# A change to a kernel

A Trainium2 kernel in Tile. Each change is traced through the code before it is run; then its result is given, and at the end why.

## The inputs

From the reference program:

~~~python
kernel_name = 'mk_decoder_postln_d2_seqx_r8_83b1b7'
~~~

The reference program's inputs, by name, type and shape:

~~~text
x: float32 [8, 128, 512]
ctx_4096: float32 [8, 128, 512]
L0_attn_Wq: float32 [512, 512]
L0_attn_bq: float32 [512]
L0_attn_Wk: float32 [512, 512]
L0_attn_bk: float32 [512]
L0_attn_Wv: float32 [512, 512]
L0_attn_bv: float32 [512]
L0_attn_Wo: float32 [512, 512]
L0_attn_bo: float32 [512]
L0_ffn_base_W: float32 [512, 512]
L0_ffn_gate_W: float32 [28, 512]
L0_ffn_lora_A: float32 [28, 8, 512]
L0_ffn_lora_B: float32 [28, 512, 8]
L1_attn_Wqkv: float32 [1536, 512]
L1_attn_q_ln_w: float32 [512]
L1_attn_q_ln_b: float32 [512]
L1_attn_k_ln_w: float32 [512]
L1_attn_k_ln_b: float32 [512]
L1_attn_Wout: float32 [512, 512]
L1_xattn_Wq: float32 [1536, 512]
L1_xattn_Wk: float32 [384, 512]
L1_xattn_Wv: float32 [384, 512]
L1_xattn_Wo: float32 [512, 1536]
L1_ffn_A: float32 [8, 16, 512]
L1_ffn_B: float32 [8, 512, 16]
L1_ffn_Wr: float32 [8, 512]
L1_ffn_br: float32 [8]
~~~

## The kernel

This version passes the check below. Parts that the changes do not touch are left out, as marked.

~~~python
import math
from contextlib import ExitStack
import numpy as np
import concourse.bass as bass
import concourse.tile as tile
from concourse import mybir
from concourse.masks import make_identity
from concourse._compat import with_exitstack
F32 = mybir.dt.float32
AF = mybir.ActivationFunctionType
ALU = mybir.AluOpType
AX = mybir.AxisListType
PSUM = bass.MemoryType.PSUM
P = 128
B, S, D = 8, 128, 512
NC = D // P
H, HD = 32, 16
E0, R0 = 28, 8
XH, KV, XD = 16, 4, 96
G = XH // KV
H1, R1 = 8, 16
TOPK = int(2 * math.log(S))
EPS = 1e-5
SCALE = 1.0 / math.sqrt(HD)
BIG = -1e30
C_CAUSAL, C_REL, C_HEAD = 0, P, 2 * P
N_MASK = 2 * P + 2
T_A, T_AS, T_IA, T_IB = 0, P, 2 * P, 3 * P
T_W, T_V, T_VS, T_JA, T_JB = 4 * P, 6 * P, 8 * P, 10 * P, 12 * P
N_DFT = 14 * P
def bc(ap, shape):
    return ap.to_broadcast(shape)
@with_exitstack
def decoder(ctx: ExitStack, tc: tile.TileContext, a: dict, out: bass.AP):
    nc = tc.nc
    glob = ctx.enter_context(tc.tile_pool(name="glob", bufs=1))
    xp = ctx.enter_context(tc.tile_pool(name="xp", bufs=10))
# ... lines 38 to 50 stand in the diff
        n = src.shape[1]
        nc.sync.dma_start(t[:, :n], src)
        return t
    def weight4(key):
        return weight(key).rearrange("p (c o) -> p c o", c=NC)
    ident = glob.tile([P, P], F32, tag="ident", name="ident")
    make_identity(nc, ident)
    neghalf = glob.tile([P, 1], F32, tag="neghalf", name="neghalf")
    nc.gpsimd.memset(neghalf, -0.5)
    masks = glob.tile([P, N_MASK], F32, tag="masks", name="masks")
    vecs = glob.tile([P, 2, NC], F32, tag="vecs", name="vecs")
    wf1 = glob.tile([P, NC * (H1 + H1 * R1) + D], F32, tag="wf1", name="wf1")
    br_bc = glob.tile([P, H1], F32, tag="br_bc", name="br_bc")
    causal = masks[:, C_CAUSAL : C_CAUSAL + P]
    rel = masks[:, C_REL : C_REL + P]
    pair = masks[:, C_HEAD : C_HEAD + 2]
    def mm_acc(ps, pairs):
        n = len(pairs)
        for i, (l, r) in enumerate(pairs):
            nc.tensor.matmul(ps, lhsT=l, rhs=r, start=(i == 0), stop=(i == n - 1))
    def normalize(dst, src, name):
        st = sm.tile([P, 6], F32, tag="bnst", name=f"st_{name}")
        nc.vector.bn_stats(st, src)
        mv = sm.tile([P, 2], F32, tag="bnmv", name=f"mv_{name}")
        nc.vector.bn_aggr(mv, st)
        ve = sm.tile([P, 1], F32, tag="ve", name=f"ve_{name}")
        nc.vector.tensor_scalar(ve, mv[:, 1:2], EPS, None, ALU.add)
        rs = sm.tile([P, 1], F32, tag="rs", name=f"rs_{name}")
        nc.gpsimd.tensor_tensor(rs, ve, neghalf, ALU.pow)
        nc.vector.tensor_scalar(dst, src, mv[:, 0:1], rs, ALU.subtract, ALU.mult)
    def add_norm(x_old, ps, name):
        r = xp.tile([P, D], F32, tag="x", name=f"x_{name}")
        nc.vector.tensor_tensor(r, ps, x_old, ALU.add)
        normalize(r, r, name)
        return r
    def transposed(src, n, width, dst, name, engines):
        for i0 in range(0, n, 4):
            k = min(4, n - i0)
            pt = bank(f"pt_{name}_{i0}")
            for i in range(k):
                nc.tensor.transpose(
                    pt[:width, i * P : (i + 1) * P],
                    src[:, (i0 + i) * width : (i0 + i + 1) * width],
                    ident,
                )
            o = dst[:, i0 : i0 + k, :]
            s = pt[:width, : k * P].rearrange("w (k t) -> w k t", k=k)
            if engines[(i0 // 4) % len(engines)] == "v":
                nc.vector.tensor_copy(o, s)
            else:
                nc.scalar.copy(o, s)
    def padded(v):
        return v[:, :, 0:3:2, :]
    class Heads16:
        def __init__(self, pool, units, bias, o_dst, name):
            self.pool, self.units, self.o_dst, self.name = pool, units, o_dst, name
            s = [banks(f"s_{name}_{i}") for i in range(2)]
            for u, (qT, kbd, _) in enumerate(units):
                for r in range(4):
                    rows = slice(32 * r, 32 * r + 32)
                    nc.tensor.matmul(
                        s[r // 2][:, r % 2, u * 256 : (u + 1) * 256],
                        lhsT=qT[rows, :], rhs=kbd[rows], start=True, stop=True,
                    )
            self.e = pool.tile([P, 16, P], F32, tag="e", name=f"e_{name}", bufs=2)
            self.m = sm.tile([P, 16], F32, tag="m", name=f"m_{name}")
            self.su = sm.tile([P, 16], F32, tag="su_a", name=f"su_{name}")
            for i in range(2):
                h = slice(8 * i, 8 * i + 8)
                bias(self.e[:, h, :], s[i], 2 * i)
                nc.vector.tensor_reduce(self.m[:, h], self.e[:, h, :], AX.X, ALU.max, negate=True)
        def exps(self, half):
            for i in range(8 * half, 8 * half + 8):
                nc.scalar.activation(
                    self.e[:, i, :], self.e[:, i, :], AF.Exp,
# ... lines 126 to 132 stand in the diff
            self.rb = self.pool.tile([P, 2, 8, HD], F32, tag="rb", name=f"rb_{self.name}", bufs=2)
            nc.gpsimd.tensor_copy(
                self.rb.rearrange("p u (r x) d -> p u r x d", r=4),
                bc(rc.rearrange("p (r u x) -> p u r x", r=4, u=2).unsqueeze(4), [P, 2, 4, 2, HD]),
            )
        def out(self):
            o = bank(f"o_{self.name}")
            for u, (_, _, v) in enumerate(self.units):
                for x in range(2):
                    for r in range(4):
                        nc.tensor.matmul(
                            o[32 * r : 32 * r + 32, u * P : (u + 1) * P],
                            lhsT=v[:, 48 * r + 16 * x : 48 * r + 16 * x + 32],
                            rhs=self.pT[:, 4 * r + 2 * u + x, :], start=(x == 0), stop=(x == 1),
                        )
            for u in range(2):
                nc.tensor.transpose(
                    o[:, (2 + u) * P : (3 + u) * P], self.rb[:, u].rearrange("p h d -> p (h d)"), ident
                )
            o4 = o.rearrange("p (x u q) -> p x u q", x=2, u=2)
# ... lines 153 to 198 stand in the diff
        late.extend(rest)
        while len(late) > lag:
# ... lines 201 to 212 stand in the diff
                return t, [lambda f=f: nc.sync.dma_start(t[:, f], a[key][:, f]) for f in range(NC)]
            def tokens(p):
                t = ap.tile([P, NC, 2 * P], F32, tag="xT", name=f"xT0_{p}")
                nc.sync.dma_start(t, a["xT"][:, p])
                return t
            nc.sync.dma_start(vecs, a["vecs"])
            wq, wq_parts = by_columns("L0_Wq")
            wk, wk_parts = by_columns("L0_Wk")
            wq_parts[0]()
            xts = [tokens(0)]
            wk_parts[0]()
            nc.sync.dma_start(masks, a["masks"])
            wv = weight4("L0_Wv")
# ... lines 226 to 229 left out
            xts.append(tokens(1))
            wo = weight4("L0_Wo")
            for b in range(B):
                xs[b] = xp.tile([P, D], F32, tag="x", name=f"x_in_{b}")
                nc.sync.dma_start(xs[b], a["x"][b])
            nc.sync.dma_start(dft, a["dft"])
            for b in range(B):
                ct = l0.tile([P, D], F32, tag=f"ct{b}", name=f"ct_{b}")
                nc.sync.dma_start(ct, a["ctx"][b])
                cts.append(ct)
# ... lines 240 to 243 left out
            nc.sync.dma_start(wf1, a["F1"])
            nc.sync.dma_start(br_bc, a["F1_br"].partition_broadcast(P))
            vs = []
            def new_values(p):
                v = ap.tile([P, 2, H // 2, 3, HD], F32, tag="v", name=f"v0_{p}")
                nc.gpsimd.memset(v[:, :, :, 1, :].rearrange("p j a d -> p (j a) d"), 0.0)
                vs.append(v)
            def values(p, j):
                pv = bank(f"pv0_{p}_{j}")
                mm_acc(pv, [(xts[p][:, c, j * P : (j + 1) * P], wv[:, c, :]) for c in range(NC)])
                by_head = lambda t: t.rearrange("p (a x d) -> p a x d", x=2, d=HD)
                nc.vector.tensor_tensor(padded(vs[p][:, j]), by_head(pv), by_head(bqkv[:, 0, :]), ALU.add)
            def queries_keys(p, f):
                pqk = bank(f"pqk0_{p}_{f}")
                mm_acc(pqk[:, : 2 * P], [(wq[:, f, c, :], xts[p][:, c, :]) for c in range(NC)])
                qT = ap.tile([P, 2 * P], F32, tag="qT", name=f"qT0_{p}_{f}")
                nc.scalar.activation(qT, pqk[:, : 2 * P], AF.Identity, bias=bq4[:, f : f + 1], scale=SCALE)
                mm_acc(pqk[:, 2 * P :], [(wk[:, f, c, :], xts[p][:, c, :]) for c in range(NC)])
                kbd = ap.tile([P, 2, 2 * P], F32, tag="kbd", name=f"kbd0_{p}_{f}")
# ... lines 263 to 275 left out
            def projection(b, oT):
                po = bank(f"po0_{b}")
                mm_acc(po, [(oT[:, b % 2, c, :], wo[:, c, :]) for c in range(NC)])
                nc.gpsimd.tensor_tensor(xs[b], xs[b], bqkv[:, 1, :], ALU.add)
                xs[b] = add_norm(xs[b], po, f"a0_{b}")
            nc.vector.tensor_scalar(bq4, vecs[:, 0, :], SCALE, None, ALU.mult)
            NP = B // 2
            steps = [(p, f) for p in range(NP) for f in range(NC)]
            oTs = []
            prev = None
            qk = queries_keys(0, 0)
            new_values(0)
            values(0, 0)
            for n, (p, f) in enumerate(steps):
                if f == 0:
                    oTs.append(ap.tile([P, 2, NC, P], F32, tag="oT", name=f"oT0_{p}"))
                qT, kbd = qk
                units = []
                for j in range(2):
                    toks = slice(j * P, (j + 1) * P)
                    v = vs[p][:, j].rearrange("p a x d -> p (a x d)")[:, f * 192 : (f + 1) * 192]
                    units.append((qT[:, toks], kbd[:, :, toks], v))
                now = Heads16(ap, units, causal_bias, oTs[p][:, :, f, :], f"a0_{p}_{f}")
                now.exps(0)
                if n + 1 < len(steps):
                    qk = queries_keys(*steps[n + 1])
                if prev:
                    prev.turn()
                now.exps(1)
                if f == 0:
                    values(p, 1)
                    if p + 2 < NP:
                        xts.append(tokens(p + 2))
                elif f == NC - 1:
                    if p + 1 < NP:
                        new_values(p + 1)
                        values(p + 1, 0)
                elif p:
                    projection(2 * p - 3 + f, oTs[p - 1])
                if prev:
                    prev.out()
                prev = now
            prev.turn()
            prev.out()
            for j in range(2):
                projection(B - 2 + j, oTs[NP - 1])
# ... lines 322 to 329 stand in the diff
                nc.tensor.matmul(pa, lhsT=dft[:, T_A : T_A + P], rhs=x, start=True, stop=True)
                xa = cp.tile([P, D], F32, tag="xa", name=f"xa_{b}")
                nc.scalar.copy(xa, pa)
                pb = banks(f"pb_{b}")
                for i, t0 in enumerate((T_A, T_AS)):
                    nc.tensor.matmul(pb[:, i, :], lhsT=dft[:, t0 : t0 + P], rhs=ct, start=True, stop=True)
                pr = cp.tile([P, 2, D], F32, tag="pr", name=f"pr_{b}")
                nc.vector.tensor_tensor(pr, pb, bc(xa.unsqueeze(1), [P, 2, D]), ALU.mult)
                pc = bank(f"pc_{b}")
                for i in range(NC):
                    cols = slice(i * P, (i + 1) * P)
                    mm_acc(pc[:, cols], [(pr[:, 0, cols], dft[:, T_IA : T_IA + P]), (pr[:, 1, cols], dft[:, T_IB : T_IB + P])])
                co = cp.tile([P, NC, P], F32, tag="co", name=f"co_{b}")
                nc.scalar.copy(co.rearrange("p c t -> p (c t)"), pc)
                top = sm.tile([P, NC, 8], F32, tag="top", name=f"top_{b}")
                nxt = sm.tile([P, NC, 8], F32, tag="nxt", name=f"nxt_{b}")
                wk1 = cp.tile([P, NC, P], F32, tag="wk1", name=f"wk1_{b}")
                wk2 = cp.tile([P, NC, P], F32, tag="wk2", name=f"wk2_{b}")
                for i in range(NC):
                    nc.vector.max(top[:, i, :], co[:, i, :])
                    nc.vector.match_replace(wk1[:, i, :], top[:, i, :], co[:, i, :], BIG)
                    nc.vector.max(nxt[:, i, :], wk1[:, i, :])
                nc.vector.memset(nxt[:, :, TOPK - 8 :], BIG)
                for i in range(NC):
                    nc.vector.match_replace(wk2[:, i, :], nxt[:, i, :], wk1[:, i, :], BIG)
                ex = cp.tile([P, NC, P], F32, tag="ex", name=f"ex_{b}", bufs=3)
                nc.gpsimd.tensor_tensor(ex, co, bc(top[:, :, 0:1], [P, NC, P]), ALU.subtract)
                nc.scalar.activation(ex, ex, AF.Exp)
                nc.vector.scalar_tensor_tensor(ex, wk2, BIG, ex, ALU.is_equal, ALU.mult)
                su = sm.tile([P, NC], F32, tag="su", name=f"su_{b}")
                nc.vector.tensor_reduce(su, ex, AX.X, ALU.add)
                rc = sm.tile([P, NC], F32, tag="rcw", name=f"rcw_{b}")
                nc.vector.reciprocal(rc, su)
                nc.gpsimd.tensor_tensor(ex, ex, bc(rc.unsqueeze(2), [P, NC, P]), ALU.mult)
                return ex
            def shifted_sum(b, ex):
                x, ct = xs[b], cts[b]
                wT = cp.tile([P, NC, P], F32, tag="wT", name=f"wT_{b}")
                transposed(ex.rearrange("p c t -> p (c t)"), NC, P, wT, f"wT_{b}", "a")
                pw = banks(f"pw_{b}")
# ... lines 370 to 374 left out
                wf = cp.tile([P, 2, D], F32, tag="wf", name=f"wf_{b}")
                nc.scalar.copy(wf, pw)
                terms = []
                for n, (t0, j0) in enumerate(((T_V, T_JA), (T_VS, T_JB))):
                    pv = banks(f"pvf_{b}_{n}")
                    for i in range(2):
                        nc.tensor.matmul(
                            pv[:, i, :], lhsT=dft[:, t0 + i * P : t0 + (i + 1) * P], rhs=ct, start=True, stop=True
                        )
                    vw = cp.tile([P, 2, D], F32, tag=f"vw{n}", name=f"vw_{b}_{n}")
                    nc.vector.tensor_tensor(vw, pv, wf, ALU.mult)
                    terms += [(dft[:, j0 + i * P : j0 + (i + 1) * P], vw[:, i, :]) for i in range(2)]
                po = bank(f"poc_{b}")
                mm_acc(po, terms)
                xs[b] = add_norm(x, po, f"c0_{b}")
            for b in range(B):
                ex = weights_of_shifts(b)
# ... lines 392 to 398 stand in the diff
        nc.gpsimd.tensor_scalar(alibi[:, h, :], rel, slope, None, ALU.mult)
    lnv = kp.tile([P, 4, D], F32, tag="lnv", name="lnv")
    nc.sync.dma_start(lnv, a["L1_ln"].partition_broadcast(P))
# ... lines 402 to 409 stand in the diff
            xT = fp.tile([P, NC, P], F32, tag="xT", name=f"xTf0_{b}")
            transposed(xs[b], NC, P, xT, f"xTf0_{b}", "a")
            pg = banks(f"pg_{b}")[:, 0, :]
            mm_acc(pg[:, :NG], [(xT[:, c, :], wga[:, c, :]) for c in range(NC)])
            lg = fp.tile([P, E0 + 6], F32, tag="lg", name=f"lg_{b}")
            nc.gpsimd.memset(lg[:, E0:], BIG)
            nc.scalar.copy(lg[:, :E0], pg[:, :E0])
            top = sm.tile([P, 8], F32, tag="topg", name=f"topg_{b}")
            nc.vector.max(top, lg)
            two = sm.tile([P, 8], F32, tag="two", name=f"two_{b}")
            nc.gpsimd.memset(two[:, 2:8], BIG)
            nc.vector.tensor_copy(two[:, 0:2], top[:, 0:2])
            lr = fp.tile([P, E0 + 6], F32, tag="lr", name=f"lr_{b}")
            nc.vector.match_replace(lr, two, lg, BIG)
            gx = fp.tile([P, E0], F32, tag="gx", name=f"gx_{b}")
            nc.vector.tensor_scalar(gx, lg[:, :E0], top[:, 0:1], None, ALU.subtract)
            nc.scalar.activation(gx, gx, AF.Exp)
            nc.vector.scalar_tensor_tensor(gx, lr[:, :E0], BIG, gx, ALU.is_equal, ALU.mult)
            su = sm.tile([P, 1], F32, tag="sug", name=f"sug_{b}")
            nc.vector.tensor_reduce(su, gx, AX.X, ALU.add)
            rc = sm.tile([P, 1], F32, tag="rcg", name=f"rcg_{b}")
            nc.vector.reciprocal(rc, su)
            nc.vector.tensor_scalar(gx, gx, rc, 16.0 / R0, ALU.mult, ALU.mult)
            hs = fp.tile([P, E0, R0], F32, tag="hs", name=f"hs_{b}")
            nc.vector.tensor_tensor(
                hs, pg[:, E0:NG].rearrange("p (e r) -> p e r", e=E0), bc(gx.unsqueeze(2), [P, E0, R0]), ALU.mult
            )
            return xT, hs
        def projection(b, xT, hs):
            hT = fp.tile([HG, 2, P], F32, tag="hT", name=f"hT_{b}")
            transposed(hs.rearrange("p e r -> p (e r)"), 2, HG, hT, f"hT_{b}", "a")
            po = bank(f"pof0_{b}")
            mm_acc(
                po,
                [(xT[:, c, :], wbase[:, c, :]) for c in range(NC)] + [(hT[:, j, :], wlb[:, j, :]) for j in range(2)],
            )
            xs[b] = add_norm(xs[b], po, f"f0_{b}")
        for b in range(B):
            r = routed(b)
# ... lines 449 to 456 stand in the diff
            return xT
        def queries_keys(b, xT):
            qk = []
            for i, (n, w) in enumerate((("q", w1q), ("k", w1k))):
                pq = bank(f"p{n}1_{b}")
                mm_acc(pq, [(xT[:, c, :], w[:, c, :]) for c in range(NC)])
                q = ap.tile([P, D], F32, tag=n, name=f"{n}1_{b}")
                nc.vector.tensor_scalar(q, pq, 8.0, -8.0, ALU.min, ALU.max)
                normalize(q, q, f"{n}1_{b}")
                nc.gpsimd.tensor_tensor(q, q, lnv[:, 2 * i, :], ALU.mult)
                nc.gpsimd.tensor_tensor(q, q, lnv[:, 2 * i + 1, :], ALU.add)
                qk.append(q)
            return qk
        def values(b, xT):
            pv = bank(f"pv1_{b}")
            mm_acc(pv, [(xT[:, c, :], w1v[:, c, :]) for c in range(NC)])
            v = ap.tile([P, H // 2, 3, HD], F32, tag="v", name=f"v1_{b}")
            nc.gpsimd.memset(v[:, :, 1, :], 0.0)
            nc.vector.tensor_scalar(padded(v), pv.rearrange("p (a x d) -> p a x d", x=2, d=HD), 8.0, -8.0, ALU.min, ALU.max)
            return v.rearrange("p a x d -> p (a x d)")
        def turned_both(b, q, k):
            qT = ap.tile([P, NC, P], F32, tag="qT", name=f"qT1_{b}")
            transposed(q, NC, P, qT, f"qT1_{b}", "a")
            pt = bank(f"pTk1_{b}")
            for c in range(NC):
                nc.tensor.transpose(pt[:, c * P : (c + 1) * P], k[:, c * P : (c + 1) * P], ident)
            kbd = ap.tile([P, 2, D], F32, tag="kbd", name=f"kbd1_{b}")
            nc.vector.tensor_tensor(kbd, bc(pt.unsqueeze(1), [P, 2, D]), bc(pair.unsqueeze(2), [P, 2, D]), ALU.mult)
            return qT, kbd
        def projection(b, oT):
            po = bank(f"po1_{b}")
            mm_acc(po, [(oT[:, c, :], w1o[:, c, :]) for c in range(NC)])
            xs[b] = add_norm(xs[b], po, f"a1_{b}")
        def alibi_bias(f):
            def bias(e, s, r0):
                heads = alibi[:, 8 * f : 8 * f + 16, :].rearrange("p (u r x) k -> p r u (x k)", u=2, r=4)
                nc.vector.tensor_tensor(
                    e.rearrange("p (r u x) k -> p r u (x k)", r=2, u=2),
                    s.rearrange("p r (u y) -> p r u y", u=2),
                    heads[:, r0 : r0 + 2],
                    ALU.add,
                )
            return bias
        xT = turned_tokens(0)
        qk = turned_both(0, *queries_keys(0, xT))
        v = values(0, xT)
        xT = turned_tokens(1)
        prev = oT_before = None
        for b in range(B):
            qT, kbd = qk
            v_now = v
            oT = ap.tile([P, NC, P], F32, tag="oT", name=f"oT1_{b}")
            for f in (0, 2):
                units = []
                for i in (f, f + 1):
                    feats = slice(i * P, (i + 1) * P)
                    units.append((qT[:, i, :], kbd[:, :, feats], v_now[:, i * 192 : (i + 1) * 192]))
                now = Heads16(ap, units, alibi_bias(f), oT[:, f : f + 2, :], f"a1_{b}_{f}")
                now.exps(0)
                if b + 1 < B:
                    if f == 0:
                        raw = queries_keys(b + 1, xT)
                    else:
                        qk = turned_both(b + 1, *raw)
                        v = values(b + 1, xT)
                if prev:
                    prev.turn()
                now.exps(1)
                if f == 2:
                    if b:
                        projection(b - 1, oT_before)
                    if b + 2 < B:
                        xT = turned_tokens(b + 2)
                if prev:
                    prev.out()
                prev = now
            oT_before = oT
        prev.turn()
        prev.out()
# ... lines 536 to 627 stand in the diff
                    for g in range(KV):
                        nc.tensor.matmul(
                            po[32 * g : 32 * g + 32, :],
# ... lines 631 to 640 stand in the diff
                po,
                [
                    (oT[:, i % NS, i // NS * P : (i // NS + 1) * P], wos[i // 4][:, i % 4, :])
                    for i in range(NX)
# ... lines 645 to 681 stand in the diff
            m = sm.tile([P, 1], F32, tag="m1", name=f"m1_{b}")
            nc.vector.tensor_reduce(m, lg, AX.X, ALU.max)
            nc.vector.tensor_scalar(lg, lg, m, None, ALU.subtract)
            nc.scalar.activation(lg, lg, AF.Exp)
            su = sm.tile([P, 1], F32, tag="su1", name=f"su1_{b}")
            nc.vector.tensor_reduce(su, lg, AX.X, ALU.add)
            rc = sm.tile([P, 1], F32, tag="rc1", name=f"rc1_{b}")
            nc.vector.reciprocal(rc, su)
            nc.vector.tensor_scalar(lg, lg, rc, H1 * 32.0 / R1, ALU.mult, ALU.mult)
            ls = fp.tile([P, H1, R1], F32, tag="ls", name=f"ls_{b}")
            nc.vector.tensor_tensor(
# ... lines 693 to 709 stand in the diff
    t[:, C_CAUSAL : C_CAUSAL + P] = np.where(k <= q, 0.0, BIG)
    t[:, C_REL : C_REL + P] = np.where(k <= q, k - q, -1e32)
    t[:, C_HEAD : C_HEAD + 2] = (np.arange(P)[:, None] // HD) % 2 == np.arange(2)
    return t
def _slots(n, chunk):
    f = np.concatenate([64 * chunk + np.arange(64)] * 2)
    cos = np.arange(P) < 64
    last = np.zeros(P, bool)
    if chunk == 0:
        f[64], cos[64], last[64] = n // 2, True, True
    return f, cos, last
def _analysis(n, chunk, length, swapped):
    f, cos, last = _slots(n, chunk)
    w = 2 * np.pi * ((np.arange(length)[:, None] * f) % n) / n
    t = np.where(cos != swapped, np.cos(w), np.sin(w))
    return np.where(last & swapped, 0.0, t)
def _synthesis(n, chunk, crossed, sign):
    f, cos, last = _slots(n, chunk)
    w = 2 * np.pi * ((f[:, None] * np.arange(P)) % n) / n
    c = np.where((f == 0) | last, 1.0, 2.0)[:, None] / n
    t = c * (np.sin(w) * np.where(cos, sign, -sign)[:, None] if crossed else np.cos(w))
    return np.where(last[:, None], 0.0, t) if crossed else t
def _dft_table():
# ... lines 733 to 737 left out
    for c in range(2):
        i = slice(c * P, (c + 1) * P)
# ... lines 740 to 749 left out
def _layouts(i):
    x, c = i["x"], i["ctx_4096"]
    xT = x.reshape(B // 2, 2 * P, NC, P).transpose(3, 0, 2, 1)
    cT = c.reshape(B // 2, 2 * S, NC, P).transpose(3, 0, 2, 1)
    wqkv = i["L1_attn_Wqkv"]
    cols = lambda v: v.reshape(NC, P).T
# ... lines 756 to 791 left out
    NS = XD // 32
# ... lines 793 to 813 left out
~~~

## The check

Each version is built for the chip and then run in the instruction-level simulator with its race detector on. The run must end, and the outputs must be finite and agree with the reference within bounds. A version can fail by a data race, a semaphore race, a deadlock, NaN or inf, wrong values, a read of memory that it has not written, or a refusal by the build. The simulator fills memory that was never written with NaN and refuses most reads of bytes that still belong to an earlier tile. Tile gives a tile its slot at its first write; tiles of one tag take their slots in the order in which the code first writes them, while other ready work may be reordered; a deadlock over slots is found when the kernel is built. The race detector takes semaphore waits and drains, with what follows from them, as order. Queue order serves between TensorE's matmuls and transposes, except in the row-tile case below; on another engine it does not order a compute instruction's write after an earlier compute instruction's read, whatever the distance. It also counts as data races, when nothing orders them, two engines on one PSUM bank and 32-partition quadrant, reads included; two matmuls from different row tiles of one tiling mode into one bank and quadrant; and two Pool instructions in which different Q7 cores both read or both write the same 16 partitions, the cores being counted from each operand's start partition. A wait on an engine's compute instruction covers its earlier compute instructions. Most reads of SBUF or PSUM bytes last written under another tensor's name are refused, padding included.

## Change 1, to the kernel above

~~~diff
--- before.py
+++ after.py
@@ -38,13 +38,13 @@
     wp = ctx.enter_context(tc.tile_pool(name="wp", bufs=8))
     sm = ctx.enter_context(tc.tile_pool(name="sm", bufs=4))
     ps1 = ctx.enter_context(tc.tile_pool(name="ps1", bufs=4, space=PSUM))
-    wide = []
-    def stage_banks(stage, **kw):
-        return tc.tile_pool(name=f"ps_{stage}", space=PSUM, reuse_waits="tile", **kw)
+    ps2 = ctx.enter_context(tc.tile_pool(name="ps2", bufs=2, space=PSUM))
+    def stage(name, bufs):
+        return tc.tile_pool(name=name, bufs=bufs, reuse_waits="tile")
     def bank(name):
         return ps1.tile([P, 512], F32, tag="ps1", name=name)
     def banks(name):
-        return wide[-1].tile([P, 2, 512], F32, tag="ps2", name=name)
+        return ps2.tile([P, 2, 512], F32, tag="ps2", name=name)
     def weight(key):
         src = a[key]
         t = wp.tile([P, 2048], F32, tag="w", name=f"w_{key}")
@@ -126,7 +126,7 @@
                     bias=self.m[:, i : i + 1], accum_out=self.su[:, i : i + 1],
                 )
         def turn(self):
-            self.pT = self.pool.tile([P, 16, P], F32, tag="pT", name=f"pT_{self.name}", bufs=2)
+            self.pT = self.pool.tile([P, 16, P], F32, tag="pT", name=f"pT_{self.name}", bufs=1)
             transposed(self.e.rearrange("p h k -> p (h k)"), 16, P, self.pT, self.name, "va")
             rc = sm.tile([P, 16], F32, tag="rc", name=f"rc_{self.name}")
             nc.vector.reciprocal(rc, self.su)
@@ -153,46 +153,6 @@
             rT = self.pool.tile([P, 2, P], F32, tag="rT", name=f"rT_{self.name}")
             nc.scalar.copy(rT, o4[:, 1])
             nc.vector.tensor_tensor(self.o_dst, o4[:, 0], rT, ALU.mult)
-    def heads16(pool, units, bias, o_dst, name, flip):
-        s = wide[-1].tile([P, 4, 512], F32, tag="s4", name=f"s_{name}")
-        for u, (qT, kbd, _) in enumerate(units):
-            for r in range(4):
-                rows = slice(32 * r, 32 * r + 32)
-                nc.tensor.matmul(
-                    s[:, r, u * 256 : (u + 1) * 256], lhsT=qT[rows, :], rhs=kbd[rows], start=True, stop=True
-                )
-        e = pool.tile([P, 16, P], F32, tag="e", name=f"e_{name}", bufs=2)
-        m = sm.tile([P, 16], F32, tag="m", name=f"m_{name}")
-        su = sm.tile([P, 16], F32, tag="su_a", name=f"su_{name}")
-        rc = sm.tile([P, 16], F32, tag="rc", name=f"rc_{name}")
-        for r0 in (0, 2):
-            h = slice(4 * r0, 4 * r0 + 8)
-            bias(e[:, h, :], s[:, r0 : r0 + 2, :], r0)
-            nc.vector.tensor_reduce(m[:, h], e[:, h, :], AX.X, ALU.max, negate=True)
-        for r0 in (0, 2):
-            h = slice(4 * r0, 4 * r0 + 8)
-            for i in range(4 * r0, 4 * r0 + 8):
-                nc.scalar.activation(
-                    e[:, i, :], e[:, i, :], AF.Exp, bias=m[:, i : i + 1], accum_out=su[:, i : i + 1]
-                )
-            nc.vector.reciprocal(rc[:, h], su[:, h])
-            nc.gpsimd.tensor_tensor(e[:, h, :], e[:, h, :], bc(rc[:, h].unsqueeze(2), [P, 8, P]), ALU.mult)
-        def rest():
-            pT = pool.tile([P, 16, P], F32, tag="pT", name=f"pT_{name}", bufs=2)
-            transposed(e.rearrange("p h k -> p (h k)"), 16, P, pT, name, "avvv" if flip else "vavv")
-            o = bank(f"o_{name}")
-            for u, (_, _, v) in enumerate(units):
-                for r in range(4):
-                    i = 4 * r + 2 * u
-                    nc.tensor.matmul(
-                        o[32 * r : 32 * r + 32, u * 256 : (u + 1) * 256],
-                        lhsT=v[:, 32 * r : 32 * r + 32], rhs=pT[:, i : i + 2, :], start=True, stop=True,
-                    )
-            o4 = o.rearrange("p (u x q) -> p u x q", u=2, x=2)
-            oe = pool.tile([P, 2, P], F32, tag="oe", name=f"oe_{name}")
-            nc.scalar.mul(oe, o4[:, :, 0, :], pair[:, 0:1])
-            nc.vector.scalar_tensor_tensor(o_dst, o4[:, :, 1, :], pair[:, 1:2], oe, ALU.mult, ALU.add)
-        return rest
     xs = [None] * B
     late = []
     def later(*rest, lag=2):
@@ -201,12 +161,11 @@
             late.pop(0)()
     def flush():
         later(lag=0)
-    with tc.tile_pool(name="l0", bufs=1) as l0:
+    with stage("l0", 1) as l0:
         bqkv = l0.tile([P, 2, D], F32, tag="bqkv", name="bqkv")
         dft = l0.tile([P, N_DFT], F32, tag="dft", name="dft")
         cts = []
-        with tc.tile_pool(name="a0", bufs=2) as ap, stage_banks("a0", bufs=2) as psw:
-            wide.append(psw)
+        with stage("a0", 2) as ap:
             bq4 = ap.tile([P, NC], F32, tag="bq4", name="bq4", bufs=1)
             def by_columns(key):
                 t = wp.tile([P, NC, NC, P], F32, tag="w", name=f"w_{key}")
@@ -322,8 +281,7 @@
         w1v = weight4("L1_Wv")
         w1o = weight4("L1_Wo")
         xw = {k: weight(f"X_{k}") for k in ("k", "v")}
-        with tc.tile_pool(name="c0", bufs=2) as cp, stage_banks("c0", bufs=2) as psw:
-            wide.append(psw)
+        with stage("c0", 2) as cp:
             def weights_of_shifts(b):
                 x, ct = xs[b], cts[b]
                 pa = bank(f"pa_{b}")
@@ -392,7 +350,7 @@
                 later(lambda b=b, ex=ex: shifted_sum(b, ex), lag=1)
             flush()
     a1k = ctx.enter_context(ExitStack())
-    kp = a1k.enter_context(tc.tile_pool(name="a1k", bufs=1))
+    kp = a1k.enter_context(stage("a1k", 1))
     alibi = kp.tile([P, H, P], F32, tag="alibi", name="alibi")
     for h in range(H):
         slope = float(np.float32(1.0) / np.power(np.float32(2.0), np.float32((h + 1) * 8.0 / H)))
@@ -402,8 +360,7 @@
     nc.gpsimd.tensor_scalar(lnv[:, 0:2, :], lnv[:, 0:2, :], SCALE, None, ALU.mult)
     NG = E0 + E0 * R0
     HG = E0 * R0 // 2
-    with tc.tile_pool(name="f0", bufs=4) as fp, stage_banks("f0", bufs=2) as psw:
-        wide.append(psw)
+    with stage("f0", 4) as fp:
         wga = wlora[:, : NC * NG].rearrange("p (c o) -> p c o", c=NC)
         wlb = wlora[:HG, NC * NG : NC * NG + 2 * D].rearrange("p (j o) -> p j o", j=2)
         def routed(b):
@@ -449,8 +406,7 @@
             later(lambda b=b, r=r: projection(b, *r), lag=1)
         flush()
     xw |= {k: weight(f"X_{k}") for k in ("q0", "q1")}
-    with tc.tile_pool(name="a1", bufs=2) as ap, stage_banks("a1", bufs=2) as psw:
-        wide.append(psw)
+    with stage("a1", 2) as ap:
         def turned_tokens(b):
             xT = ap.tile([P, NC, P], F32, tag="xT", name=f"xTa1_{b}")
             transposed(xs[b], NC, P, xT, f"xTa1_{b}", "a")
@@ -536,92 +492,107 @@
         projection(B - 1, oT)
     a1k.close()
     xw |= {k: weight(f"X_{k}") for k in ("q2", "o0", "o1", "o2")}
-    with tc.tile_pool(name="x1", bufs=2) as ap, stage_banks("x1", bufs=1) as psw:
-        wide.append(psw)
+    with stage("x1", 2) as ap, stage("f1", 2) as fp:
         NS = XD // 32
         NX = G * NS
         wqs = [xw[f"q{i}"].rearrange("p (c o) -> p c o", c=NC) for i in range(3)]
         wk = xw["k"][:, : NC * KV * XD].rearrange("p (c o) -> p c o", c=NC)
         wv = xw["v"][:, : NC * KV * XD].rearrange("p (c o) -> p c o", c=NC)
         wos = [xw[f"o{i}"].rearrange("p (c o) -> p c o", c=4) for i in range(3)]
-        def sources_values(pr):
-            src = [
-                ap.tile([P, NC, 2 * P], F32, tag="cT", name=f"cT_{pr}"),
-                ap.tile([P, NC, 2 * P], F32, tag="xT", name=f"xTx1_{pr}"),
-            ]
-            nc.sync.dma_start(src[0], a["ctxT"][:, pr])
-            for j in range(2):
-                transposed(xs[2 * pr + j], NC, P, src[1][:, :, j * P : (j + 1) * P], f"xTx1_{pr}_{j}", "a")
-            v = ap.tile([P, 2, 2, KV * XD], F32, tag="v", name=f"vx_{pr}")
-            for j in range(2):
-                for s in range(2):
-                    pv = bank(f"pvx_{pr}_{j}_{s}")
-                    mm_acc(pv[:, : KV * XD], [(src[s][:, c, j * P : (j + 1) * P], wv[:, c, :]) for c in range(NC)])
-                    nc.vector.tensor_copy(v[:, j, s, :], pv[:, : KV * XD])
-            kT = ap.tile([P, NS, 2, 2 * P], F32, tag="kT", name=f"kTx_{pr}")
-            for n in range(NS):
-                pk = bank(f"pkx_{pr}_{n}")
-                for s in range(2):
+        NL = H1 + H1 * R1
+        wra = wf1[:, : NC * NL].rearrange("p (c o) -> p c o", c=NC)
+        wb = wf1[:, NC * NL :]
+        class Front:
+            def __init__(self, pr):
+                self.pr = pr
+                self.cT = ap.tile([P, NC, 2 * P], F32, tag="cT", name=f"cT_{pr}", bufs=1)
+                nc.sync.dma_start(self.cT, a["ctxT"][:, pr])
+                self.v = ap.tile([P, 2, 2, KV * XD], F32, tag="v", name=f"vx_{pr}")
+                self.kT = ap.tile([P, NS, 2, 2 * P], F32, tag="kT", name=f"kTx_{pr}")
+                self.qT = ap.tile([P, NX, 2 * P], F32, tag="qT", name=f"qTx_{pr}")
+                self.xT = ap.tile([P, NC, 2 * P], F32, tag="xT", name=f"xTx1_{pr}", bufs=1)
+                self.pieces = [lambda s=s, j=j: self.values(s, j) for s in range(2) for j in range(2)]
+                self.pieces += [lambda n=n: self.keys(n) for n in range(NS)]
+                self.pieces += [lambda i=i: self.queries(i) for i in range(0, NX, 2)]
+            def values(self, s, j):
+                toks = slice(j * P, (j + 1) * P)
+                if s == 1:
+                    transposed(xs[2 * self.pr + j], NC, P, self.xT[:, :, toks], f"xTx1_{self.pr}_{j}", "a")
+                src = self.xT if s else self.cT
+                pv = bank(f"pvx_{self.pr}_{j}_{s}")
+                mm_acc(pv[:, : KV * XD], [(src[:, c, toks], wv[:, c, :]) for c in range(NC)])
+                nc.vector.tensor_copy(self.v[:, j, s, :], pv[:, : KV * XD])
+            def keys(self, n):
+                pk = bank(f"pkx_{self.pr}_{n}")
+                for s, src in enumerate((self.cT, self.xT)):
                     mm_acc(
                         pk[:, s * 2 * P : (s + 1) * 2 * P],
-                        [(wk[:, c, n * P : (n + 1) * P], src[s][:, c, :]) for c in range(NC)],
+                        [(wk[:, c, n * P : (n + 1) * P], src[:, c, :]) for c in range(NC)],
                     )
-                nc.vector.tensor_copy(kT[:, n], pk.rearrange("p (s t) -> p s t", s=2))
-            qT = ap.tile([P, NX, 2 * P], F32, tag="qT", name=f"qTx_{pr}")
-            return src, v, kT, qT
-        def queries(pr, src, qT, i0, n):
-            for i in range(i0, i0 + n, 2):
-                pq = bank(f"pqx_{pr}_{i}")
+                nc.vector.tensor_copy(self.kT[:, n], pk.rearrange("p (s t) -> p s t", s=2))
+            def queries(self, i):
+                pq = bank(f"pqx_{self.pr}_{i}")
                 for d in range(2):
                     w = wqs[(i + d) // 4]
                     cols = slice((i + d) % 4 * P, ((i + d) % 4 + 1) * P)
-                    mm_acc(pq[:, d * 2 * P : (d + 1) * 2 * P], [(w[:, c, cols], src[1][:, c, :]) for c in range(NC)])
-                nc.scalar.copy(qT[:, i : i + 2, :], pq.rearrange("p (d t) -> p d t", d=2))
-        def heads8x(qT, kT, pT, h0, name, flip):
-            sc = wide[-1].tile([P, KV, 512], F32, tag="s4", name=f"s_{name}")
-            for u in range(2):
-                for n in range(NS):
-                    for g in range(KV):
-                        rows = slice(32 * g, 32 * g + 32)
-                        nc.tensor.matmul(
-                            sc[:, g, u * 256 : (u + 1) * 256],
-                            lhsT=qT[rows, (h0 + u) * NS + n, :], rhs=kT[rows, n], start=(n == 0), stop=(n == NS - 1),
-                        )
-            s8 = sc.rearrange("p g (u k) -> p (g u) k", u=2)
-            m = sm.tile([P, 8], F32, tag="mx", name=f"m_{name}")
-            su = sm.tile([P, 8], F32, tag="sux", name=f"su_{name}")
-            rc = sm.tile([P, 8], F32, tag="rcx", name=f"rc_{name}")
-            e = ap.tile([P, 8, 2 * P], F32, tag="e", name=f"e_{name}", bufs=2)
-            for i0 in (0, 4):
-                nc.vector.tensor_reduce(m[:, i0 : i0 + 4], s8[:, i0 : i0 + 4, :], AX.X, ALU.max, negate=True)
-            nc.vector.tensor_scalar(m, m, 1.0 / math.sqrt(XD), None, ALU.mult)
-            for i0 in (0, 4):
-                for i in range(i0, i0 + 4):
+                    mm_acc(pq[:, d * 2 * P : (d + 1) * 2 * P], [(w[:, c, cols], self.xT[:, c, :]) for c in range(NC)])
+                nc.scalar.copy(self.qT[:, i : i + 2, :], pq.rearrange("p (d t) -> p d t", d=2))
+            def go(self, n):
+                for _ in range(min(n, len(self.pieces))):
+                    self.pieces.pop(0)()
+        class Heads8:
+            def __init__(self, qT, kT, su, h0, name):
+                self.su, self.h0, self.name = su, h0, name
+                sc = [banks(f"s_{name}_{i}") for i in range(2)]
+                for u in range(2):
+                    for n in range(NS):
+                        for g in range(KV):
+                            rows = slice(32 * g, 32 * g + 32)
+                            nc.tensor.matmul(
+                                sc[g // 2][:, g % 2, u * 256 : (u + 1) * 256],
+                                lhsT=qT[rows, (h0 + u) * NS + n, :], rhs=kT[rows, n], start=(n == 0), stop=(n == NS - 1),
+                            )
+                self.s = [t.rearrange("p g (u k) -> p (g u) k", u=2) for t in sc]
+                self.m = sm.tile([P, 8], F32, tag="mx", name=f"m_{name}")
+                for i in range(2):
+                    nc.vector.tensor_reduce(self.m[:, 4 * i : 4 * i + 4], self.s[i], AX.X, ALU.max, negate=True)
+                nc.vector.tensor_scalar(self.m, self.m, 1.0 / math.sqrt(XD), None, ALU.mult)
+                self.e = ap.tile([P, 8, 2 * P], F32, tag="e", name=f"e_{name}")
+            def exps(self, half):
+                for i in range(4):
+                    j = 4 * half + i
                     nc.scalar.activation(
-                        e[:, i, :], s8[:, i, :], AF.Exp,
-                        bias=m[:, i : i + 1], scale=1.0 / math.sqrt(XD), accum_out=su[:, i : i + 1],
+                        self.e[:, j, :], self.s[half][:, i, :], AF.Exp,
+                        bias=self.m[:, j : j + 1], scale=1.0 / math.sqrt(XD), accum_out=self.su[:, j : j + 1],
                     )
-                nc.vector.reciprocal(rc[:, i0 : i0 + 4], su[:, i0 : i0 + 4])
-                nc.gpsimd.tensor_tensor(
-                    e[:, i0 : i0 + 4, :], e[:, i0 : i0 + 4, :], bc(rc[:, i0 : i0 + 4].unsqueeze(2), [P, 4, 2 * P]), ALU.mult
-                )
-            def rest():
+            def turn(self, pT):
                 for g in range(KV):
-                    pt = bank(f"pt_{name}_{g}")
+                    pt = bank(f"pt_{self.name}_{g}")
                     for s in range(2):
                         for u in range(2):
                             i = 2 * s + u
                             nc.tensor.transpose(
-                                pt[:, i * P : (i + 1) * P], e[:, 2 * g + u, s * P : (s + 1) * P], ident
+                                pt[:, i * P : (i + 1) * P], self.e[:, 2 * g + u, s * P : (s + 1) * P], ident
                             )
-                    o = pT[:, :, g, h0 : h0 + 2, :].rearrange("p s u t -> p s (u t)")
+                    o = pT[:, :, g, self.h0 : self.h0 + 2, :].rearrange("p s u t -> p s (u t)")
                     i = pt.rearrange("p (s x) -> p s x", s=2)
-                    if g % 2 == flip:
+                    if g % 2 == 0:
                         nc.vector.tensor_copy(o, i)
                     else:
                         nc.scalar.copy(o, i)
-            return rest
-        def mixed(b, v, pT, oT):
+        def mixed(b, v, pT, su, oT):
+            rc = sm.tile([P, 2, KV, 2], F32, tag="rcx", name=f"rcx_{b}")
+            nc.vector.reciprocal(rc.rearrange("p x g u -> p (x g u)"), su.rearrange("p x i -> p (x i)"))
+            rb = ap.tile([P, G, KV, 32], F32, tag="rb", name=f"rbx_{b}", bufs=1)
+            nc.gpsimd.tensor_copy(
+                rb.rearrange("p (x u) g d -> p x u g d", x=2),
+                bc(rc.rearrange("p x g u -> p x u g").unsqueeze(4), [P, 2, 2, KV, 32]),
+            )
+            pr = bank(f"prx_{b}")
+            for h in range(G):
+                nc.tensor.transpose(pr[:, h * P : (h + 1) * P], rb[:, h].rearrange("p g d -> p (g d)"), ident)
+            rT = ap.tile([P, 512], F32, tag="rT", name=f"rTx_{b}", bufs=1)
+            nc.scalar.copy(rT, pr)
             for n in range(NS):
                 po = bank(f"o_x1_{b}_{n}")
                 for s in range(2):
@@ -631,10 +602,7 @@
                             lhsT=v[:, s, g * XD + 32 * n : g * XD + 32 * n + 32],
                             rhs=pT[:, s, g].rearrange("p h t -> p (h t)"), start=(s == 0), stop=(s == 1),
                         )
-                if n == 1:
-                    nc.scalar.copy(oT[:, n, :], po)
-                else:
-                    nc.vector.tensor_copy(oT[:, n, :], po)
+                nc.vector.tensor_tensor(oT[:, n, :], po, rT, ALU.mult)
         def projection(b, oT):
             po = bank(f"pox_{b}")
             mm_acc(
@@ -645,37 +613,10 @@
                 ],
             )
             xs[b] = add_norm(xs[b], po, f"x1_{b}")
-        NP = B // 2
-        ready = sources_values(0)
-        queries(0, ready[0], ready[3], 0, NX)
-        for pr in range(NP):
-            src, v, kT, qT = ready
-            for j in range(2):
-                b = 2 * pr + j
-                toks = slice(j * P, (j + 1) * P)
-                pT = ap.tile([P, 2, KV, G, P], F32, tag="pT", name=f"pT_x1_{b}", bufs=1)
-                for h0 in (0, 2):
-                    later(heads8x(qT[:, :, toks], kT[:, :, :, toks], pT, h0, f"x1_{b}_{h0}", h0 // 2), lag=1)
-                    if pr + 1 < NP:
-                        if (j, h0) == (0, 2):
-                            ready = sources_values(pr + 1)
-                        elif j == 1:
-                            queries(pr + 1, ready[0], ready[3], h0 // 2 * 6, 6)
-                def rest(b=b, v=v[:, j], pT=pT):
-                    oT = ap.tile([P, NS, 512], F32, tag="oT", name=f"oTx_{b}")
-                    mixed(b, v, pT, oT)
-                    projection(b, oT)
-                later(rest, lag=1)
-        flush()
-    NL = H1 + H1 * R1
-    with tc.tile_pool(name="f1", bufs=4) as fp, stage_banks("f1", bufs=2) as psw:
-        wide.append(psw)
-        wra = wf1[:, : NC * NL].rearrange("p (c o) -> p c o", c=NC)
-        wb = wf1[:, NC * NL :]
         def scored(b):
             xT = fp.tile([P, NC, P], F32, tag="xT", name=f"xTf1_{b}")
             transposed(xs[b], NC, P, xT, f"xTf1_{b}", "a")
-            pl = banks(f"pl_{b}")[:, 0, :]
+            pl = bank(f"pl_{b}")
             mm_acc(pl[:, :NL], [(xT[:, c, :], wra[:, c, :]) for c in range(NC)])
             lg = sm.tile([P, H1], F32, tag="lg1", name=f"lg1_{b}")
             nc.vector.tensor_tensor(lg, pl[:, :H1], br_bc, ALU.add)
@@ -693,17 +634,71 @@
                 ls, pl[:, H1:NL].rearrange("p (h r) -> p h r", h=H1), bc(lg.unsqueeze(2), [P, H1, R1]), ALU.mult
             )
             return ls
-        def projection(b, ls):
+        def last(b, ls):
             lT = fp.tile([P, 1, P], F32, tag="lT", name=f"lT_{b}")
             transposed(ls.rearrange("p h r -> p (h r)"), 1, P, lT, f"lT_{b}", "a")
             po = bank(f"pof1_{b}")
             nc.tensor.matmul(po, lhsT=lT[:, 0, :], rhs=wb, start=True, stop=True)
             y = add_norm(xs[b], po, f"f1_{b}")
             nc.sync.dma_start(out[b], y)
+        front = Front(0)
+        front.go(13)
+        nxt = prev = None
+        done = []
+        low = []
+        def low_rank():
+            if done:
+                b = done.pop(0)
+                ls = scored(b)
+                if low:
+                    low.pop(0)()
+                low.append(lambda: last(b, ls))
+        mix = None
         for b in range(B):
-            ls = scored(b)
-            later(lambda b=b, ls=ls: projection(b, ls), lag=1)
-        flush()
+            pr, j = divmod(b, 2)
+            if j == 0 and nxt:
+                front = nxt
+            toks = slice(j * P, (j + 1) * P)
+            su = sm.tile([P, 2, 8], F32, tag="sux", name=f"su_x1_{b}")
+            for hh in range(2):
+                now = Heads8(front.qT[:, :, toks], front.kT[:, :, :, toks], su[:, hh], 2 * hh, f"x1_{b}_{hh}")
+                now.exps(0)
+                if hh == 0:
+                    if prev:
+                        prev.turn(pT)
+                    now.exps(1)
+                    if mix:
+                        mix()
+                    if j == 0:
+                        nxt = Front(pr + 1) if 2 * pr + 2 < B else None
+                    if nxt:
+                        nxt.go(1 + j)
+                    else:
+                        low_rank()
+                else:
+                    if nxt:
+                        nxt.go(3)
+                    else:
+                        low_rank()
+                    pT = ap.tile([P, 2, KV, G, P], F32, tag="pT", name=f"pT_x1_{b}", bufs=1)
+                    prev.turn(pT)
+                    now.exps(1)
+                    if nxt:
+                        nxt.go(2)
+                    else:
+                        low_rank()
+                prev = now
+            def mix(b=b, v=front.v[:, j], pT=pT, su=su):
+                oT = ap.tile([P, NS, 512], F32, tag="oT", name=f"oTx_{b}", bufs=1)
+                mixed(b, v, pT, su, oT)
+                projection(b, oT)
+                done.append(b)
+        prev.turn(pT)
+        low_rank()
+        mix()
+        while done:
+            low_rank()
+        low.pop(0)()
 def _mask_table():
     q, k = np.arange(P)[:, None], np.arange(P)[None, :]
     t = np.zeros((P, N_MASK), np.float32)
~~~

### Trace

1. The diff, hunk by hunk.
   - Pool head: `wide`/`stage_banks` give way to a global `ps2` (2 slots of 2 banks) and a `stage` helper that puts `reuse_waits="tile"` on SBUF pools.
   - `Heads16.turn`: tag `pT` goes from 2 slots to 1.
   - The function `heads16` is removed.
   - l0, a0, c0, a1k, f0 and a1 are opened through `stage`, with no PSUM pool of their own.
   - x1 and f1 are merged into one stage. It adds `Front`, `Heads8`, a new `mixed` with `rb`, `pr` and `rT`, `last`, `low_rank`, and a new driver loop.
   - `scored` takes `bank` instead of `banks`. Tags `sux` and `rcx` grow to 16 floats.

2. PSUM size. `ps1` has 4 slots of [P,512] F32, 4 banks. `ps2` has 2 slots of [P,2,512], 4 KiB each, 4 banks. That makes 8 of 8. The stages a0, c0, f0 and a1 had two-slot pools for `banks`, so they keep the same number. No printed line still names `wide`.

3. `pT` with one slot in `Heads16`. Does any turn come before the preceding `out`? In both a0 and a1 the trip is `prev.turn()`, `now.exps(1)`, `prev.out()`, `prev = now`, and each tail is `prev.turn()`, `prev.out()`. The matmuls reading `pT` precede the next turn's transposes on TensorE, and the next copies into `pT` wait for them. No cycle arises.

4. SBUF of the merged stage, per partition: cT 4, xT 4, v 2×6, kT 2×6, qT 2×12, e 2×8, rb 2, rT 2, pT 16, oT 6 KiB, 98 KiB in all. f1 adds 2×(2 + 0.5 + 0.5) = 6 KiB, making 104. The old x1 held cT 8, xT 8, v 12, kT 12, qT 24, e 16, pT 16, oT 12, which is 108. The `sm` growth is 2 tags × 4 slots × 32 B = 256 B. The sum falls in x1, and in a0 and a1 `pT` falls by 8 KiB each.

5. Count of pieces. `pieces` holds 4 values, 3 keys and 12/2 = 6 queries, 13 in all, and `front.go(13)` empties Front(0). For the others, j = 0 gives 1 + 3 + 2 = 6 and j = 1 gives 2 + 3 + 2 = 7, total 13. Front(1) is complete when b = 2 executes `front = nxt`. Every column of qT, kT and v is written before use.

6. One-slot cT and xT. Front(1) is made at b = 0, hh = 0; its DMA into cT needs Front(0).cT free, whose last reader was keys(2), already written. Its xT is first written in the third piece, after all reads of Front(0).xT. For Front(2) at b = 2, the same holds since Front(1) finished at b = 1.

   For v with two slots, Front(2).v needs the slot of Front(0).v, last read by the mix of b = 1. At b = 2, hh = 0, `mix()` stands before `nxt = Front(pr + 1)`, so that read comes first.

   For xs, Front(2) transposes xs[4] and xs[5], and projection has only replaced xs[0] and xs[1].

7. Score banks. Row tile g writes `sc[g // 2][:, g % 2, ...]`, so each of the four row tiles has its own bank. Can two row tiles meet in one bank of consecutive heads? A slot is given again only after `exps` has read it, which orders them. Within bank g, u = 0 finishes n = 0..2 before u = 1 starts. The Trainium skill's PSUM page says a starting matmul clears the bits of the bank but not its data, so the finished u = 0 half stands.

   VectorE reduces both tiles before `m` is scaled, and the Exps need `m`, so the two engines do not read the same bank together. Both ps2 slots are freed by exps(1), which precedes the next constructor on either branch.

8. Tile `e`, two slots. At b = 0, hh = 1, exps(0) writes the second slot while prev's e is unread; `prev.turn(pT)` then reads the first. At b = 1, hh = 0, the new e takes the slot turned then. There are never three live.

9. Tile `pT` of x1, one slot. b = 0: allocated at hh = 1, heads 0 and 1 filled. b = 1, hh = 0: `prev.turn(pT)` still names b = 0's tile and fills heads 2 and 3, then `mix()` reads all four. b = 1, hh = 1 allocates anew, after those reads. The default arguments of `mix` captured b = 0's pT, su and v. After b = 7, `prev.turn(pT)` precedes `mix()`.

10. Indices of the late normalisation. `exps` writes su[:, 4*half + i]; with i = 2(g % 2) + u this is 2g + u. `rc` is (x, g, u) over the flattened (x, i), matching. `rb` puts x, u, g, d at head 2x + u. The transpose of rb[:, h] gives partition 32g + d, column hP + t, holding 1/su for group g, head h, token t.

    `po` has rows 32g + d and columns (h t), so the factors align. All 16 sums are written by the four `exps` calls before `mix`.

    Legality: the Pool copy has four free dimensions, as the one in `Heads16.turn` has, whose u, r, x, d strides also do not merge; both operands are SBUF. The final multiply has one PSUM input and rT in SBUF. The transposes are 128 by 128 and fill one bank.

11. `po` in `mixed`: s outer, g inner, start at s = 0 for each quadrant. The clearing is per quadrant, so g = 1 starting does not harm g = 0. Contraction is over all 128 rows, so only column tiles differ.

12. Low-rank tail. nxt becomes None at b = 6 with done = [0..5]. Calls: b = 6 pops 0, 1, 2; b = 7 first mixes 6, then pops 3, 4, 5. After the loop 6 is popped, 7 is mixed, and the while pops 7. Each call runs the preceding `last`, and `low.pop(0)()` writes out[7]. All eight outputs are stored.

    `low_rank` binds b and ls locally, so the closure is not late. ls lives twice at most, with two slots. The `pl` bank is released by the product into ls; `last` comes after that.

13. Tag `x`, ten slots. Eight token tiles are live, plus the new sum or y. When y is made, its source has its last read in the same add, and earlier y tiles are released by their DMA. A waiting allocation depends only on earlier work.

14. `reuse_waits="tile"` on SBUF. Does memory of a closed stage get rewritten while its readers run? The printed lines show the option already in use on PSUM pools that follow one another, but its effect in SBUF is in no printed line, and the Trainium skill does not say. This remains the one point that the code does not settle, and no concrete unordered pair can be named from it.

15. Weighing. Counts, slot lifetimes, bank ownership and index maps all agree. The riskiest new access is the single-slot pT refilled in x1, closed by `mix()` standing at hh = 0 before the allocation at hh = 1. The remaining doubt is the SBUF use of the reuse option. The forecast is that the version passes.

Verdict before the run: it passes the check (chance of passing: 83 in 100).

### Result

The version passed the check.

## Why change 1 passed

A near version deadlocked:

~~~text
DeadlockException: Deadlock detected!
Tile cT_3_6224 (needed by I-6225, InstDMACopy from kernel.py::509) is waiting for a slot of tag 'cT' of pool 'x1' (bufs=1); all of that tag's slots are held by cT_2_5704.
Tile vx_2_5706 (needed by I-5752, InstTensorCopy from kernel.py::524) is waiting for a slot of tag 'v' of pool 'x1' (bufs=2); all of that tag's slots are held by vx_0_5144, vx_1_5276.
Tile prx_1_5816 (needed by I-5817, InstMatmult from kernel.py::593) is waiting for a slot of tag 'ps1' of pool 'ps1' (bufs=4); all of that tag's slots are held by pvx_2_0_0_5747, pvx_2_0_1_5793, pvx_2_1_0_5753, pvx_2_1_1_5805.
[cut]
~~~

From that version to this one (the hunks that bear on the fault; 4 others are left out):

~~~diff
--- before.py
+++ after.py
@@ -657,27 +657,35 @@
         for b in range(B):
             pr, j = divmod(b, 2)
-            if j == 0:
-                if nxt:
-                    front = nxt
-                nxt = Front(pr + 1) if 2 * pr + 2 < B else None
+            if j == 0 and nxt:
+                front = nxt
             toks = slice(j * P, (j + 1) * P)
-            pT = ap.tile([P, 2, KV, G, P], F32, tag="pT", name=f"pT_x1_{b}", bufs=1)
             su = sm.tile([P, 2, 8], F32, tag="sux", name=f"su_x1_{b}")
             for hh in range(2):
-                now = Heads8(front.qT[:, :, toks], front.kT[:, :, :, toks], pT, su[:, hh], 2 * hh, f"x1_{b}_{hh}")
+                now = Heads8(front.qT[:, :, toks], front.kT[:, :, :, toks], su[:, hh], 2 * hh, f"x1_{b}_{hh}")
                 now.exps(0)
-                if nxt:
-                    nxt.go(2)
+                if hh == 0:
+                    if prev:
+                        prev.turn(pT)
+                    now.exps(1)
+                    if mix:
+                        mix()
+                    if j == 0:
+                        nxt = Front(pr + 1) if 2 * pr + 2 < B else None
+                    if nxt:
+                        nxt.go(1 + j)
+                    else:
+                        low_rank()
                 else:
-                    low_rank()
-                if prev:
-                    prev.turn()
-                now.exps(1)
-                if nxt:
-                    nxt.go(2 if (j, hh) == (0, 0) else 1)
-                else:
-                    low_rank()
-                if mix and hh == 0:
-                    mix()
+                    if nxt:
+                        nxt.go(3)
+                    else:
+                        low_rank()
+                    pT = ap.tile([P, 2, KV, G, P], F32, tag="pT", name=f"pT_x1_{b}", bufs=1)
+                    prev.turn(pT)
+                    now.exps(1)
+                    if nxt:
+                        nxt.go(2)
+                    else:
+                        low_rank()
                 prev = now
             def mix(b=b, v=front.v[:, j], pT=pT, su=su):
~~~

The version could most easily have broken at the two-slot tag `v` in x1. `Front(2)` needs the slot of `vx_0`, and its last reader is the mix of b = 1. At b = 2, hh = 0 the code runs `mix()` before `nxt = Front(pr + 1)` and `nxt.go(1 + j)`, so those reads are written before the first write of `vx_2`.

The near version made the Front at the top of b = 2. It ran `nxt.go(2)` and then `nxt.go(2 if (j, hh) == (0, 0) else 1)`, and only after that `mix()`. Four value pieces were therefore written first. Their banks `pvx_2_0_0`, `pvx_2_0_1`, `pvx_2_1_0` and `pvx_2_1_1` hold all four `ps1` slots, and their copies wait for `vx_2`. That tile waits for a slot held by `vx_0` or `vx_1`. The mix that would free `vx_0` takes `prx_1` as its first PSUM tile, before the matmuls that read `v`, and `prx_1` waits for a `ps1` bank.

The message names both slot waits, and the code gives the two links between them (the copies that read the `pvx_2` banks, and the mix that reads `vx_0`), so the cycle is closed. The wait of `cT_3` on `cT_2` is likely a consequence. The rule, that tiles of one tag get their slots in the order in which the code first writes them, comes from the stated check, and the message agrees.

On a chip. No chip run of this version is shown, and a pass in the simulator leaves that open.

The trace in hindsight. Step 6 decided it: it names `vx_0`'s last reader as the mix of b = 1 and closes on `mix()` standing before the new Front.

Step 12 is false in one phrase, "Each call runs the preceding `last`": of the eight calls the first, at b = 6, finds `low` empty, so seven run one, and `low.pop(0)()` runs the eighth. All eight outputs are still stored. The other counts hold: 13 pieces as 6 + 7, and 98 + 6 = 104 KiB against 108.

Step 15 calls the `pT` refill the riskiest access, while the near run broke on `v` and the `ps1` banks. Step 14 left the effect of `reuse_waits="tile"` in SBUF open; the pass settles this for the check.

To carry over. When a pipelined loop starts filling the next group's tiles early, find the last reader of the slot that each one reuses. Check that this reader is written before the new fills, or that fills waiting for the slot cannot hold anything which the reader itself needs, such as every PSUM bank.
